# A change to a kernel

A Trainium2 kernel in Tile. Each change is traced through the code before it is run; then its result is given, and at the end why.

## The inputs

From the reference program:

~~~python
kernel_name = 'mk_gnn_resnorm_d4_gnn_r8_3fb17f'
~~~

The reference program's inputs, by name, type and shape:

~~~text
x: float32 [6250, 64]
src: int32 [206250]
dst: int32 [206250]
edge_attr_64: float32 [206250, 64]
L0_gnn_M_W: float32 [64, 128]
L0_gnn_M_b: float32 [64]
L0_gnn_U_W: float32 [64, 128]
L0_gnn_U_b: float32 [64]
L1_gnn_W1: float32 [64, 32]
L1_gnn_b1: float32 [32]
L1_gnn_W2: float32 [32, 64]
L1_gnn_b2: float32 [64]
L2_gnn_W_node: float32 [64, 64]
L2_gnn_W_edge: float32 [64, 64]
L2_gnn_attn_query: float32 [4, 16]
L2_gnn_attn_key: float32 [4, 16]
L2_gnn_attn_edge: float32 [4, 16]
L2_gnn_bias: float32 [64]
L3_gnn_W1: float32 [64, 64]
L3_gnn_b1: float32 [64]
L3_gnn_gamma1: float32 [64]
L3_gnn_beta1: float32 [64]
L3_gnn_W2: float32 [64, 64]
L3_gnn_b2: float32 [64]
L3_gnn_gamma2: float32 [64]
L3_gnn_beta2: float32 [64]
~~~

## The kernel

This version passes the check below. Parts that the changes do not touch are left out, as marked.

~~~python
from contextlib import ExitStack
import concourse.bass as bass
from concourse import mybir
from concourse.bass import ds
from concourse.masks import make_identity
from concourse._compat import with_exitstack
F32 = mybir.dt.float32
BF16 = mybir.dt.bfloat16
FP8 = mybir.dt.float8e4
I32 = mybir.dt.int32
I8 = mybir.dt.int8
AF = mybir.ActivationFunctionType
OP = mybir.AluOpType
AX = mybir.AxisListType
DVE = mybir.EngineType.DVE
PSUM = bass.MemoryType.PSUM
DRAM = bass.MemoryType.DRAM
L = 128
LF = 125
W = 128
R = 64
# ... lines 22 to 26 left out
NBC = 8
# ... lines 28 to 31 left out
def tile_gnn_resnorm(ctx: ExitStack, tc, a, out, J):
    nc = tc.nc
    x_in, src, dst, xe_in = a["x"], a["src"], a["dst"], a["edge_attr_64"]
    N, D = x_in.shape
    E = src.shape[0]
    NB = -(-N // L)
    NP = NB * L
# ... lines 39 to 43 left out
    H = a["L2_gnn_attn_query"].shape[0]
    HD = D // H
    HID = a["L1_gnn_W1"].shape[1]
    CW = D + H
# ... lines 48 to 50 left out
    const = ctx.enter_context(tc.tile_pool(name="const", bufs=1))
    keep = ctx.enter_context(tc.tile_pool(name="keep", bufs=1))
    small = ctx.enter_context(tc.tile_pool(name="small", bufs=2))
    dram = ctx.enter_context(tc.tile_pool(name="dram", bufs=1, space=DRAM))
    ps_t = ctx.enter_context(tc.tile_pool(name="ps_t", bufs=2, space=PSUM))
    ps_m = ctx.enter_context(tc.tile_pool(name="ps_m", bufs=2, space=PSUM))
    ps_a = ctx.enter_context(tc.tile_pool(name="ps_a", bufs=2, space=PSUM))
    ps_0 = ExitStack()
    sums_in = [ps_0.enter_context(tc.tile_pool(name="ps_s0", bufs=1, space=PSUM))]
    ps_c = ps_0.enter_context(tc.tile_pool(name="ps_c", bufs=1, space=PSUM))
    in_order = ExitStack()
    in_order.enter_context(tc.manual_schedule())
    def chunks(n=NBC):
        return [(b, min(n, NB - b)) for b in range(0, NB, n)]
    x = keep.tile([L, NB, D], F32, name="x")
    nc.vector.memset(x[:, NB - 1, :], 0.0)
    for b0, nb in chunks():
        if b0 + nb < NB:
            nc.sync.dma_start(x[:, b0:b0 + nb, :], x_in[b0 * L:(b0 + nb) * L, :].rearrange("(b p) c -> p b c", p=L))
        else:
            assert nb == 1
            nc.sync.dma_start(x[0:NL, b0, :], x_in[b0 * L:N, :])
# ... lines 73 to 77 left out
    def weights(name, v, eng=nc.sync):
        k, m = v.shape
# ... lines 80 to 92 left out
    def row_of(o, n, lo, f):
        nc.vector.tensor_scalar(lo, n, 7, None, op0=OP.arith_shift_right)
        nc.vector.tensor_scalar_mul(f, n, float(NB))
        nc.vector.scalar_tensor_tensor(o, lo, 1.0 - L * NB, f, op0=OP.mult, op1=OP.add)
    ident = const.tile([128, 128], F32, name="ident")
    make_identity(nc, ident)
    tab_d = dram.tile([NP, D], F32, name="tab_d")
    tabg_d = [dram.tile([NP, (HID, HID, D, D)[i]], F32, name=f"tabg_d{i}") for i in range(4)]
    tab2_d = dram.tile([NP, CW], F32, name="tab2_d")
    tabq_d = dram.tile([NP, 2 * H], F32, name="tabq_d")
    we_d = dram.tile([E, H], F32, name="we_d")
    rows_d = dram.tile([E + R, CW], F32, name="rows_d")
    hl_d = dram.tile([E + R, 2], BF16, name="hl_d")
    adj_d = dram.tile([NC, L, NB * 2 * L], FP8, name="adj_d")
    tab = keep.tile([L, NB, CW], F32, name="tab")
    acc = keep.tile([128, NP + W], F32, name="acc")
    dis = keep.tile([L, NB], F32, name="dis")
# ... lines 110 to 116 left out
    acc_v = acc[:, 0:NP].rearrange("c (b p) -> c b p", p=L)
    win = keep.tile([1, 2, S], I32, name="win")
    def bc(v, n):
        return v[:L, None, :n].to_broadcast([L, NB, n])
    def per_node(v, n):
        return v[:, :, None].to_broadcast([L, NB, n])
    def features(v, b0, nb):
        c = v.shape[-1]
        g = 128 // c
        pt = ps_t.tile([128, NBC // 2, L], F32, name="pt")
        n = -(-nb // g)
        for i in range(n):
            k = min(g, nb - i * g)
            nc.tensor.transpose(pt[0:k * c, i, :], v[:, b0 + i * g:b0 + i * g + k, :].rearrange("p b c -> p (b c)"), ident)
        vT = small.tile([128, NBC // 2, L], F32, name="vT")
        for i0, n, k in ((0, nb // g, g * c), (nb // g, 1, nb % g * c)):
            if n and k:
                nc.scalar.copy(vT[0:k, i0:i0 + n, :], pt[0:k, i0:i0 + n, :])
        return vT
    def products(vT, c, w, nb):
        g, m = w.shape[1:]
        pm = ps_m.tile([L, NBC if m <= D else NBC // 2, m], F32, name="pm")
        for i in range(-(-nb // g)):
            k = min(g, nb - i * g)
            nc.tensor.matmul(pm[:, i * g:i * g + k, :].rearrange("p b m -> p (b m)"), vT[0:k * c, i, :],
                             w[0:k * c, 0:k, :].rearrange("q b m -> q (b m)"), start=True, stop=True)
        return pm[:, 0:nb, :]
    def linear(v, w, evict):
        flying = None
        for b0, nb in chunks() + [(NB, 0)]:
            nxt = (features(v, b0, nb), b0, nb) if nb else None
            if flying:
                vT, b1, n = flying
                evict(products(vT, v.shape[-1], w, n), slice(b1, b1 + n))
            flying = nxt
    def from_acc(c, evict):
        for b0, nb in chunks(4):
            pm = ps_m.tile([L, 4, c], F32, name="pm")
            for i in range(nb):
                nc.tensor.matmul(pm[:, i, :], acc_v[0:c, b0 + i, :], ident[0:c, 0:c],
                                 start=True, stop=True)
            evict(pm[:, :nb, :], slice(b0, b0 + nb))
    def rstd(out_, in_, inv_n, eps):
        nc.vector.tensor_scalar(out_, in_, inv_n, eps, op0=OP.mult, op1=OP.add)
# ... lines 161 to 164 left out
    def norm(v, sq):
        nb = v.shape[1]
        st = small.tile([L, NBC], F32, name="st")[:, 0:nb]
        nc.vector.tensor_reduce(st, v, AX.X, OP.add)
        nc.vector.tensor_scalar_mul(st, st, 1.0 / D)
        nc.vector.tensor_sub(v, v, st[:, :, None].to_broadcast([L, nb, D]))
        nc.scalar.activation(sq, v, AF.Square)
        yield
        sv = small.tile([L, NBC], F32, name="sv")[:, 0:nb]
        nc.vector.tensor_reduce(sv, sq, AX.X, OP.add)
        nc.vector.tensor_scalar(sv, sv, 1.0 / D, LN_EPS, op0=OP.mult, op1=OP.add)
        nc.scalar.activation(sv, sv, AF.Sqrt)
        yield
        nc.vector.reciprocal(sv, sv)
        nc.vector.tensor_mul(v, v, sv[:, :, None].to_broadcast([L, nb, D]))
        yield
    def split(v, parts, rest):
        nc.scalar.copy(parts[0], v)
        yield
        nc.vector.tensor_sub(rest, v, parts[0])
        nc.scalar.copy(parts[1], rest)
        yield
        nc.vector.tensor_sub(rest, rest, parts[1])
        nc.scalar.copy(parts[2], rest)
        yield
    END = object()
    def advance(live):
        for g in live[:]:
            if next(g, END) is END:
                live.remove(g)
    def drive(gens, lag):
        gens, live, t = list(gens), [], 0
        while gens or live:
            if gens and t % lag == 0:
                live.append(gens.pop(0))
            advance(live)
# ... lines 201 to 204 left out
    pk = st0.enter_context(tc.tile_pool(name="pk", bufs=1))
# ... lines 206 to 208 left out
    ohd = st0.enter_context(tc.tile_pool(name="ohd", bufs=2))
    l0 = st0.enter_context(tc.tile_pool(name="l0", bufs=2))
    gp = st0.enter_context(tc.tile_pool(name="gp", bufs=3))
    ohp = st0.enter_context(tc.tile_pool(name="ohp", bufs=2))
    prep = ExitStack()
    pp = prep.enter_context(tc.tile_pool(name="pp", bufs=1))
# ... lines 215 to 218 left out
    def early(pool, shape, name, like, dtype):
        t = pool.tile(like, dtype, name=name)
        n = 1
        for k in shape[1:]:
            n *= k
        f = "p j w -> p (j w)"
        return (t.rearrange(f)[0:shape[0], 0:n * 4 // (2 if dtype == BF16 else 4)]).bitcast(I32)
# ... lines 226 to 234 left out
    for b0, nb in chunks() + [(NB, 0)]:
        if nb:
            flying.append((b0, nb, features(x, b0, nb)))
        if len(flying) > 1 or not nb:
            b1, n, vT = flying.pop(0)
            bs = slice(b1, b1 + n)
            nc.vector.tensor_add(tab[:, bs, 0:D], products(vT, D, m_wh, n), m_b[:L, None, :].to_broadcast([L, n, D]))
            written.append(bs)
        if len(written) > 1 or not nb:
            for bs in written[:-1] if nb else written:
                nc.scalar.dma_start(tab_v[:, bs, :], tab[:, bs, 0:D])
            written = written[-1:]
        if b0 == 0:
# ... lines 248 to 261 left out
    def ends_in(b):
        return min(S, -(-(a_block * (b + 1) + SLACK + R) // LJ)) - 1
# ... lines 264 to 266 left out
    w_bd = const.tile([128, 2, CW], F32, name="w_bd")
# ... lines 268 to 280 left out
    nc.vector.tensor_copy(ident_h, ident)
# ... lines 282 to 290 left out
    nc.vector.tensor_copy(ident_c, ident)
    stack2 = const.tile([128, D], F32, name="stack2")
    for i in range(2):
        nc.vector.tensor_copy(stack2[i * D:(i + 1) * D, :], ident[i * D:(i + 1) * D, i * D:(i + 1) * D])
    stack4 = const.tile([4 * HID, HID], F32, name="stack4")
    for i in range(4):
        h_ = slice(i * HID, (i + 1) * HID)
        nc.vector.tensor_copy(stack4[h_, :], ident[h_, h_])
    below = const.tile([128, 128], F32, name="below")
    nc.vector.tensor_scalar(below, iota, iota_p[:, 0:1], None, op0=OP.is_gt)
    zero = const.tile([R, CW], F32, name="zero")
# ... lines 302 to 305 left out
    def digits(hi, lo, n, lo_n, f):
        nc.vector.tensor_scalar(lo_n, n, 7, None, op0=OP.arith_shift_right)
        nc.vector.tensor_copy(lo, lo_n)
        nc.vector.scalar_tensor_tensor(hi, lo_n, -float(L), f, op0=OP.mult, op1=OP.add)
# ... lines 310 to 314 left out
    for i, op in enumerate((OP.min, OP.max)):
        pe = ps_t.tile([S, L], F32, name="pt")
        nc.tensor.transpose(pe, ends[:, i, :], ident[:L, :L])
# ... lines 318 to 324 left out
    for i in range(2):
        nc.tensor.transpose(pw[:, i, :], end2[:, i:i + 1], ident[:S, :S])
# ... lines 327 to 333 left out
    nc.vector.tensor_sub(dst_w, dst_w, base_b[:, :, None].to_broadcast([L, S, J]))
# ... lines 335 to 343 left out
    def gather(g, c, table, idx):
        n = idx.shape[0]
# ... lines 346 to 372 left out
    def one_hot(ohp, rel, j0, places):
        n = rel.shape[0]
        oh = ohp.tile([L, JH, W], F32, name="oh")
        nc.vector.tensor_tensor(oh[0:n], places[0:n, None, :].to_broadcast([n, JH, W]),
                                rel[:, j0:j0 + JH, None].to_broadcast([n, JH, W]), op=OP.is_equal)
        return oh
    def window_sums(pa, vals, oh, j0):
        n, c = vals.shape[0], pa.shape[0]
        for j in range(j0, j0 + JH):
            nc.tensor.matmul(pa, vals[:, j, 0:c], oh[0:n, j - j0, :], start=(j == 0), stop=(j == J - 1))
    def add_sums(pa, base):
        span = acc[0:pa.shape[0], ds(base, W)]
        nc.vector.tensor_add(span, span, pa)
    def add_window(ohp, vals, c, rel, base):
        n = rel.shape[0]
        pa = sums_in[-1].tile([c, W], F32, name="pa")
        for j0 in range(0, J, JH):
            window_sums(pa, vals[0:n], one_hot(ohp, rel, j0, iota), j0)
        add_sums(pa, base)
    def first_of(s):
        why = "a destination, and the accumulator is a window longer than the nodes"
        i = slice(s, s + 1) if isinstance(s, int) else ds(s, 1)
        return nc.values_load(win[0:1, 0, i], engines=(DVE,), min_val=0, max_val=N - 1,
                              skip_runtime_bounds_check_because=why)
    def windows(s, v, window):
# ... lines 398 to 400 left out
        i = slice(s, s + 1) if isinstance(s, int) else ds(s, 1)
# ... lines 402 to 409 left out
    def degrees(ohd, todo):
        count = ps_a.tile([L, NB], F32, name="pA")
        def products(i, o_h, o_l):
            n = of(todo[i])
            for j in range(J):
                nc.tensor.matmul(count, o_h[0:n, j, :], o_l[0:n, j, :], start=(i + j == 0),
                                 stop=(i == len(todo) - 1 and j == J - 1))
        before = None
        for i, s in enumerate(todo):
            o_h = ohd.tile([L, J, L], BF16, name="oA")
            nc.vector.tensor_tensor(o_h, iota_c[:L, None, 0:L].to_broadcast([L, J, L]),
                                    dst_h[:, s, :, None].to_broadcast([L, J, L]), op=OP.is_equal)
            o_l = ohd.tile([L, J, NB], BF16, name="oB")
            nc.vector.tensor_tensor(o_l, iota_c[:L, None, 0:NB].to_broadcast([L, J, NB]),
                                    dst_l[:, s, :, None].to_broadcast([L, J, NB]), op=OP.is_equal)
            if before:
                products(*before)
            before = i, o_h, o_l
            yield
        products(*before)
# ... lines 430 to 443 left out
        while k < NB + 1:
# ... lines 445 to 452 left out
        nc.vector.tensor_scalar(start[:, 0, :], start[:, 0, :], float(E), float(CW), op0=OP.min, op1=OP.mult)
# ... lines 454 to 456 left out
        rstd(dis, dg, 1.0, 1.0)
        yield
    def adjacency(adp, ohd):
        def fetch(c):
            slots = adp.tile([L, 2, R, 2], BF16, name="slots", bufs=3)
# ... lines 462 to 464 left out
        def turn(c, slots):
            used = adp.tile([L, 2, R], BF16, name="used")
            nc.vector.tensor_tensor(used, deg[:, 2 * c:2 * c + 2, None].to_broadcast([L, 2, R]),
                                    iota_c[:L, None, 0:R].to_broadcast([L, 2, R]), op=OP.is_gt)
            nc.vector.tensor_mul(used, used, slots[:, :, :, 0])
            pt = ps_t.tile([128, 2, 128], BF16, name="pt")
            nc.tensor.transpose(pt[:, 0, 0:L], used.rearrange("p a r -> p (a r)"), ident_h[:L, :L])
            nc.tensor.transpose(pt[:, 1, 0:L], slots[:, :, :, 1].rearrange("p a r -> p (a r)"),
                                ident_h[:L, :L])
            hlT = adp.tile([128, 2, L], BF16, name="hlT")
            nc.vector.tensor_copy(hlT, pt[:, :, 0:L])
            return hlT
        def one_hots(hlT, q0):
            o_h = ohd.tile([128, QS, L], BF16, name="oA")
            nc.vector.tensor_tensor(o_h, iota_c[:, None, 1:L + 1].to_broadcast([128, QS, L]),
                                    hlT[:, 0, q0:q0 + QS, None].to_broadcast([128, QS, L]), op=OP.is_equal)
            o_l = ohd.tile([128, QS, 2 * NB], BF16, name="oB")
            nc.vector.tensor_tensor(
                o_l, iota_2[:, None, :].to_broadcast([128, QS, 2 * NB]),
                hlT[:, 1, q0:q0 + QS, None].to_broadcast([128, QS, 2 * NB]), op=OP.is_equal)
            return o_h, o_l
        def products(c, q0, adj, o_h, o_l):
            for q1 in range(0, QS, 4):
                pA = ps_a.tile([L, 4, 2, NB], F32, name="pA")
                for q in range(4):
                    nc.tensor.matmul(pA[:, q].rearrange("p a l -> p (a l)"), o_h[:, q1 + q, :],
                                     o_l[:, q1 + q, :], start=True, stop=True)
                nc.scalar.copy(adj[:, :, :, q0 + q1:q0 + q1 + 4], pA.rearrange("p q a l -> p l a q"),
                               saturate=False)
        def check(c, q0, adj):
            above = adp.tile([L, NB, 2, QS], BF16, name="above", bufs=1)
            nc.scalar.activation(above, adj[:, :, :, q0:q0 + QS], AF.Relu, bias=less[:, 0:1],
                                 accum_out=most_a[:, (c * L + q0) // QS:(c * L + q0) // QS + 1])
            if q0 + QS == L:
                for a in range(min(2, NB - 2 * c)):
                    v = adj[:, 2 * c + a, a, :]
                    nc.vector.tensor_tensor(v, v, ident_c, op=OP.add, saturate=False)
                nc.sync.dma_start(adj_d[c].bitcast(I8), adj.rearrange("p l a q -> p (l a q)").bitcast(I8))
        slots = [fetch(0), fetch(1)]
        yield
        hlT = turn(0, slots.pop(0))
        todo = []
        for c in range(NC):
            adj = adp.tile([L, NB, 2, L], FP8, name="adj")
            if c + 2 < NC:
                slots.append(fetch(c + 2))
            for q0 in range(0, L, QS):
                oo = one_hots(hlT, q0)
                if q0 == L - 2 * QS and slots:
                    hlT_n = turn(c + 1, slots.pop(0))
                if len(todo) > 0:
                    products(*todo[-1])
                if len(todo) > 1:
                    check(*todo.pop(0)[:3])
                todo.append((c, q0, adj, *oo))
                yield
            hlT = hlT_n
        products(*todo[-1])
# ... lines 523 to 528 stand in the diff
            nc.sync.dma_start(xe[0:of(s)], edges_of(xe_in, s))
            return xe
        def fetch_g(s):
            g = gp.tile([L, J, D], F32, name="g")
            gather(g, D, tab_d, at(src_1 if s < S1 else src_sb, s))
            return g
        def edge_products(pool, todo):
            xTs, pms = [], []
            def turn():
                xe, m, k = next(todo, (None, 0, 0))
                if xe is None:
                    return
                pt = ps_t.tile([128, 3, L], F32, name="pt")
                for i in range(3):
                    nc.tensor.transpose(
                        pt[:, i, 0:m], xe[0:m, 6 * k + 2 * i:6 * k + 2 * i + 2, :].rearrange("p a c -> p (a c)"),
                        ident[:m, :m])
                xT = pool.tile([128, 3, L], F32, name="xT", bufs=3)
                nc.scalar.copy(xT[:, :, 0:m], pt[:, :, 0:m])
                xTs.append(xT[:, :, 0:m])
            def ahead():
                turn()
                if xTs:
                    xT = xTs.pop(0)
                    m = xT.shape[-1]
                    pm = ps_m.tile([L, 3, 2 * CW], F32, name="pm")
                    for i in range(3):
                        nc.tensor.matmul(pm[0:m, i, :], xT[:, i, :], w_bd_f, start=True, stop=True)
                    pms.append(pm[0:m])
            turn()
            ahead()
            return ahead, pms
        def messages(pool, s, g, products, first_time, fill=lambda k: None, then=None):
            m = of(s)
            ahead, pms = products
            we = pool.tile([L, J, H], F32, name="we")
            for k in range(J // 6):
                ahead()
                fill(k)
                pv = pms.pop(0).rearrange("p i (a c) -> p (i a) c", a=2)
                js = slice(6 * k, 6 * k + 6)
                nc.vector.tensor_add(g[0:m, js, :], g[0:m, js, :], pv[:, :, 0:D])
                if first_time:
                    nc.vector.tensor_copy(we[0:m, js, :], pv[:, :, D:CW])
                if then:
                    nc.scalar.activation(g[0:m, js, :], g[0:m, js, :], AF.Relu)
                    then(js)
            if not then:
                nc.scalar.activation(g[0:m], g[0:m], AF.Relu)
            if first_time:
                nc.sync.dma_start(edges_of(we_d, s), we[0:m])
            return g
        def last_messages(s, g, products, before):
            rel, n = at(dst_w, s), of(s)
            ohs = [one_hot(ohp, rel, j0, iota_c[:, 0:W]) for j0 in range(0, J, JH)]
            before()
            pa = sums_in[-1].tile([D, W], F32, name="pa")
            def add(js):
                for j in range(js.start, js.stop):
                    nc.tensor.matmul(pa, g[0:n, j, :], ohs[j // JH][0:n, j % JH, :], start=(j == 0), stop=(j == J - 1))
            base = first_of(s)
            messages(l0, s, g, products, True, then=add)
            add_sums(pa, base)
# ... lines 592 to 597 left out
        u_w2 = const.tile([D, D], F32, name="u_w2")
        nc.sync.dma_start(u_w2, uwT[D:2 * D, :])
        g1_w1, g1_w2 = weights("g1_w1", a["L1_gnn_W1"]), weights("g1_w2", a["L1_gnn_W2"])
        g2_wn = const.tile([128, 2, CW + H], F32, name="g2_wn")
# ... lines 602 to 607 left out
        g1_b1, g1_b2 = row("L1_gnn_b1", HID), row("L1_gnn_b2", D)
# ... lines 609 to 612 left out
        for v, at_c in ((a_k, D), (a_q, CW)):
            nc.vector.tensor_mul(wa2, wn2, v)
            nc.vector.tensor_reduce(wa4, wa2.rearrange("p (h d) -> p h d", h=H), AX.X, OP.add)
            for i in range(2):
                nc.vector.tensor_copy(g2_wn[i * D:(i + 1) * D, i, at_c:at_c + H], wa4[i * D:(i + 1) * D, :])
        nc.vector.tensor_mul(we2, we2, a_e)
        we4 = const.tile([128, H], F32, name="we4")
        nc.vector.tensor_reduce(we4, we2.rearrange("p (h d) -> p h d", h=H), AX.X, OP.add)
        for i in range(2):
            nc.vector.tensor_copy(w_bd[i * D:(i + 1) * D, i, D:CW], we4[i * D:(i + 1) * D, :])
        w_bd_f = w_bd.rearrange("p a c -> p (a c)")
        row_of(src_sb, src_i, lo_i, dig)
        prep.close()
        def x_part():
# ... lines 627 to 638 stand in the diff
                if 1 < s < S:
                    xes.append(fetch_xe(s))
                g_next = g_0 if s == 0 else fetch_g(s) if s < S else None
                if s < n_count:
                    steps = [counting] * 4
                else:
                    upto = -(-n_build * (s - n_count + 1) // (S - n_count))
                    steps, done = [building] * (upto - done), upto
                ohs = []
                def add_late():
                    nonlocal late_sum
                    if late_sum:
                        add_sums(*late_sum)
                    late_sum = None
                def fill(k):
                    if steps:
# ... lines 655 to 660 stand in the diff
                    while steps:
# ... lines 662 to 667 stand in the diff
                    pa = sums_in[-1].tile([D, W], F32, name="pa")
                    for i, oh in enumerate(ohs):
                        window_sums(pa, g, oh, i * JH)
                    late_sum = pa, first_of(s - 1)
                while steps:
                    next(steps.pop(), None)
                g = g_next
    ps_0.close()
    ps_s = ctx.enter_context(tc.tile_pool(name="ps_s", bufs=2, space=PSUM))
    sums_in.append(ps_s)
    late = ctx.enter_context(tc.tile_pool(name="late", bufs=1))
    hb = late.tile([L, NB, D], F32, name="hb")
    den = late.tile([L, NB, H], F32, name="den")
    qs = late.tile([L, NB, 2 * H], F32, name="qs")
# ... lines 682 to 703 stand in the diff
            return None, None, [t[:, :, i * c:(i + 1) * c] for i in range(3)], stack4
        t = ag.tile([L, NB, 2 * c], BF16, name=name, bufs=1)
        one = ag.tile([L, NB, c], BF16, name="one", bufs=1)
        return t, one, [t[:, :, 0:c], t[:, :, c:2 * c], one], stack2
    def load_counts(ag, k, nk, sources):
        n = sources.stop - sources.start
        adj = ag.tile([L, 2, n, 2 * L], FP8, name="adj", bufs=3)
        for i in range(nk):
            nc.sync.dma_start(adj[:, i].rearrange("p l q -> p (l q)").bitcast(I8),
                              adj_d[k + i][:, sources.start * 2 * L:sources.stop * 2 * L].bitcast(I8))
        return adj
    def by_halves(add, bs, part, one, c, sources):
        last_one = sources.stop - 1
        for b in range(bs.start, min(bs.stop, last_one)):
            add(b, slice(0, 2 * c), part, b == sources.start, False)
        for b in range(bs.start, bs.stop):
            add(b, slice(b % 2 * c, b % 2 * c + c), one, False, False)
        if bs.stop == sources.stop:
            add(last_one, slice(0, 2 * c), part, False, True)
    def aggregate(ag, three, c, post, aside=lambda k: None, made=(), lag=2, bank=None,
                  loaded={}, sources=slice(0, NB), others=None):
        part, one, parts, stack = three
        m = 128
        live = []
        last_loads = {}
        def sums(pa, bs):
            nb = bs.stop - bs.start
            sa = ag.tile([m, 4 * L], F32, name="sa")
            pa = pa.rearrange("m a q -> m (a q)")[:, 0:nb * L]
            if others is None:
                nc.scalar.copy(sa[:, 0:nb * L], pa)
            else:
                nc.vector.tensor_add(sa[:, 0:nb * L], others[:, bs.start * L:bs.stop * L], pa)
            yield
            pm = ps_m.tile([L, 4, c], F32, name="pm")
# ... lines 739 to 741 left out
            yield from post(pm[:, 0:nb, :], bs)
        ks = list(range(0, NC, 2))
        for k in [k for k in ks if k in loaded] + [k for k in ks if k not in loaded]:
# ... lines 745 to 747 left out
            if k in loaded:
                adj = loaded[k]
            else:
                adj = load_counts(ag, k, nk, sources)
# ... lines 752 to 754 left out
            pa = bank if first_group and bank is not None else ps_a.tile([m, 2, 2 * L], F32, name="pA")
            steps, per_step = 0, 18 if part is None else 6
            def add(b, ps, t, start, stop):
                nonlocal steps
                nc.tensor.matmul(pa[ps, 0:nk, 0:w], t[:, b, :], adj[:, 0:nk, b - sources.start, 0:w],
                                 start=start, stop=stop)
                steps += 1
                if steps % per_step == 0:
                    advance(live)
            def add_blocks(bs):
                if part is None:
                    for n in range(3 * bs.start, 3 * bs.stop):
                        q = n % 4
                        add(n // 3, slice(q * c, q * c + c), parts[n % 3], n < 4, n >= 3 * NB - 4)
                    return
                by_halves(add, bs, part, one, c, sources)
            def followed(g, bs):
                yield from g
# ... lines 773 to 777 left out
            live.append(sums(pa, slice(2 * k, 2 * k + nb)))
            aside(k)
        while live:
            advance(live)
        return last_loads
    groups = [slice(b, b + n) for b, n in chunks(4)]
    def general(t_d, v, c, o, post):
        to_dram(t_d, v, c)
        nc.vector.memset(acc[0:c, :], 0.0)
        def one(s):
            g = ag.tile([L, J, c], F32, name="g", bufs=1)
            gather(g, c, t_d, row_of_edges(ag, src, s))
            windows(s, g, lambda v, rel, base: add_window(ag, v, c, rel, base))
        all_supertiles(one)
        from_acc(c, lambda pm, bs: nc.vector.tensor_add(o[:, bs, :], pm, v[:, bs, 0:c]))
        for bs in groups:
            for _ in post(o[:, bs, :], bs):
# ... lines 795 to 813 stand in the diff
        nc.vector.tensor_add(o, o, by_column(g1_b1, bs))
        nc.vector.scalar_tensor_tensor(h_2[:, bs, :], o, 0.0, by_node(dis, bs, HID), op0=OP.max, op1=OP.mult)
        yield from split(h_2[:, bs, :], [p[:, bs, :] for p in three_2[2]], o)
    def attention_table(v, bs):
        nb = bs.stop - bs.start
        nc.vector.tensor_mul(h_1[:, bs, :], v, by_node(dis, bs, HID))
        yield
        vT = features(h_1, bs.start, nb)
        yield
        pm = products(vT, HID, g1_w2, nb)
        yield
        nc.vector.tensor_add(acc_x[:, bs, :], pm, x[:, bs, :])
        yield from norm(acc_x[:, bs, :], squares(nb))
        vT = features(acc_x, bs.start, nb)
        yield
        pm = products(vT, D, g2_wn, nb)
        yield
        nc.scalar.copy(tab[:, bs, :], pm[:, :, 0:CW])
        nc.scalar.copy(qs[:, bs, 0:H], pm[:, :, CW:CW + H])
        yield
        nc.scalar.dma_start(tab2_d.rearrange("(p b) c -> p b c", p=L)[:, bs, :], tab[:, bs, :])
# ... lines 835 to 843 stand in the diff
        nc.vector.scalar_tensor_tensor(x, acc_x, 2.0, bc(g2_b, D), op0=OP.mult, op1=OP.add)
    residual2()
    def after(bs):
        nb = bs.stop - bs.start
        d = den[:, bs, :]
        nc.vector.tensor_scalar_max(d, d, 1.0 / BIG)
        nc.vector.reciprocal(d, d)
        v, o = x[:, bs, :], hb[:, bs, :].rearrange("p b (h d) -> p b h d", h=H)
        nc.vector.tensor_mul(o, o, d[:, :, :, None].to_broadcast([L, nb, H, HD]))
        nc.vector.tensor_add(v, v, hb[:, bs, :])
        yield from norm(v, tab[:, bs, 0:D])
        vT = features(x, bs.start, nb)
        yield
        pm = products(vT, D, g3_w[0], nb)
        yield
        nc.vector.tensor_mul(tab[:, bs, 0:D], pm, by_node(dis, bs, D))
    groups2 = groups[:-2] + [slice(groups[-2].start, NB)]
    q_c = ps_s.tile([L, NB, H], F32, name="pa")
# ... lines 862 to 864 left out
    with tc.tile_pool(name="gp2", bufs=4) as gp, tc.tile_pool(name="l2", bufs=4) as l2, \
            tc.tile_pool(name="beside", bufs=2) as bp:
        def sums_beside(bs):
            t = bp.tile([L, 4, 3 * D], BF16, name="parts")
            yield from split(tab[:, bs, 0:D], [t[:, :, i * D:(i + 1) * D] for i in range(3)], hb[:, bs, :])
            flying = before = None
            for k in list(range(0, NC, 2)) + [NC, NC]:
# ... lines 872 to 880 left out
                if flying:
                    k, nk, adj = flying
                    nb = min(2 * nk, NB - 2 * k)
                    pm = ps_m.tile([2 * D, 2, 2 * L], F32, name="pm")
                    def add(b, ps, v, start, stop):
                        b, w = b - bs.start, nb * L // nk
                        nc.tensor.matmul(pm[ps, 0:nk, 0:w], v[:, b, :], adj[:, 0:nk, b, 0:w], start=start, stop=stop)
                    by_halves(add, bs, t[:, :, 0:2 * D], t[:, :, 2 * D:3 * D], D, bs)
# ... lines 889 to 891 left out
        def step_beside(n):
            for _ in range(n):
                if beside and next(beside[0], END) is END:
                    beside.pop(0)
        def fetch2(s):
            we = gp.tile([L, J, H], F32, name="we")
            nc.scalar.dma_start(we[0:of(s)], edges_of(we_d, s))
            g = gp.tile([L, J, CW], F32, name="g")
            gather(g, CW, tab2_d, at(src_sb, s))
            return we, g
        def put(s, we, g):
            n = of(s)
            nc.vector.tensor_add(g[0:n, :, D:CW], g[0:n, :, D:CW], we[0:n])
            nc.sync.dma_start(edges_of(rows_d, s), g[0:n])
        def fetch_runs(b):
            rows = l2.tile([L, R, CW], F32, name="rows", bufs=3)
            s = ends_in(b)
# ... lines 909 to 911 left out
        def attention(b, rows):
            cap = l2.tile([L, R], F32, name="cap", bufs=2)
            nc.vector.tensor_scalar(cap, iota[:, 0:R], deg_m[:, b:b + 1], -BIG, op0=OP.subtract, op1=OP.mult)
            pA = ps_a.tile([L, 2, R, H], F32, name="pA")
            lg, ex = pA[:, 0], pA[:, 1]
            nc.vector.tensor_add(lg, rows[:, :, D:CW], q_c[:, b:b + 1, :].to_broadcast([L, R, H]))
            same = l2.tile([L, R, H], F32, name="same", bufs=2)
            nc.scalar.copy(same, lg)
            nc.vector.scalar_tensor_tensor(lg, same, SLOPE, lg, op0=OP.mult, op1=OP.max)
            nc.vector.tensor_tensor(lg, lg, cap[:, :, None].to_broadcast([L, R, H]), op=OP.min)
# ... lines 922 to 924 left out
            nc.vector.tensor_sub(lg, lg, mx.to_broadcast([L, R, H]))
            nc.scalar.activation(ex, lg, AF.Exp)
            hn = rows[:, :, 0:D].rearrange("p r (h d) -> p r h d", h=H)
            nc.vector.tensor_mul(hn, hn, ex[:, :, :, None].to_broadcast([L, R, H, HD]))
            nc.vector.tensor_reduce(den[:, b, :], ex.rearrange("p r h -> p h r"), AX.X, OP.add)
            if b < NB - 3:
                nc.vector.tensor_reduce(hb[:, b, :], rows[:, :, 0:D].rearrange("p r c -> p c r"), AX.X, OP.add)
                return None
            pm = ps_m.tile([L, 4, D], F32, name="pm")
            for r in range(0, R, 4):
                nc.tensor.matmul(pm, ident, rows[:, r:r + 4, 0:D], start=(r == 0), stop=(r + 4 == R))
            return b, pm
        def attentions(fetched):
            before = None
            for d in fetched + [None]:
                nxt = attention(*d) if d else None
                if before:
                    b, pm = before
                    nc.vector.tensor_reduce(hb[:, b, :], pm.rearrange("p r c -> p c r"), AX.X, OP.add)
                before = nxt
            for b, _ in fetched:
                if b + 1 == groups2[len(after_done)].stop:
                    after_done.append(b)
                    bs = groups2[len(after_done) - 1]
                    for _ in after(bs):
                        pass
                    if bs.stop < NB:
                        beside.append(sums_beside(bs))
        after_done, beside = [], []
        flying, fetched, b = None, [], 0
        for s in range(S + 2):
# ... lines 956 to 962 left out
            while b < NB and ends_in(b) <= s - 1:
                fetched.append((b, fetch_runs(b)))
# ... lines 965 to 967 left out
        while b < NB or fetched:
# ... lines 969 to 971 left out
        while beside:
            step_beside(1)
    def general_attention(l2):
        def max_window(t, rel, base):
            n = rel.shape[0]
            lm = l2.tile([L, H, W], F32, name="lm")
            part = l2.tile([L, H, W], F32, name="part")
            for j0 in range(0, J, JH):
                oh = one_hot(l2, rel, j0, iota)
                nc.vector.tensor_scalar(oh[0:n], oh[0:n], 2 * BIG, -BIG, op0=OP.mult, op1=OP.add)
                to = part if j0 else lm
                for h in range(H):
                    mk = l2.tile([L, JH, W], F32, name="mk")
                    nc.vector.tensor_tensor(mk[0:n], oh[0:n],
                                            t[0:n, j0:j0 + JH, h:h + 1].to_broadcast([n, JH, W]), op=OP.min)
                    nc.vector.tensor_reduce(to[0:n, h, :], mk[0:n].rearrange("p j w -> p w j"), AX.X, OP.max)
# ... lines 988 to 990 left out
            for h in range(H):
                nc.tensor.transpose(pt[:, h, 0:n], lm[0:n, h, :], ident[0:n, 0:n])
            sm = l2.tile([W, H], F32, name="sm")
            nc.vector.tensor_reduce(sm, pt[:, :, 0:n], AX.X, OP.max)
            px = ps_a.tile([H, W], F32, name="pA")
            nc.tensor.transpose(px, sm, ident[:W, :W])
# ... lines 997 to 999 left out
        def scores(s):
            n = of(s)
            g = l2.tile([L, J, CW], F32, name="g")
            gather(g, CW, tab2_d, row_of_edges(l2, src, s))
            t = l2.tile([L, J, H], F32, name="t")
            nc.sync.dma_start(t[0:n], edges_of(we_d, s))
            nc.vector.tensor_add(g[0:n, :, D:CW], g[0:n, :, D:CW], t[0:n])
            nc.sync.dma_start(edges_of(rows_d, s), g[0:n])
            nc.vector.tensor_copy(t[0:n], g[0:n, :, D:CW])
# ... lines 1009 to 1013 left out
        nc.vector.memset(acc[0:CW, :], 0.0)
        def sums(s):
            n = of(s)
            g = l2.tile([L, J, CW], F32, name="g")
# ... lines 1018 to 1021 left out
            nc.vector.tensor_add(lg, g[0:n, :, D:CW], qd[0:n, :, 0:H])
            leaky(lg, lg)
            nc.vector.tensor_sub(lg, lg, qd[0:n, :, H:2 * H])
            nc.scalar.activation(g[0:n, :, D:CW], lg, AF.Exp)
            hn = g[0:n, :, 0:D].rearrange("p j (h d) -> p j h d", h=H)
            nc.vector.tensor_mul(hn, hn, g[0:n, :, D:CW, None].to_broadcast([n, J, H, HD]))
            windows(s, g, lambda v, rel, base: add_window(l2, v, CW, rel, base))
        all_supertiles(sums)
        def sums_of(pm, bs):
            nc.scalar.copy(hb[:, bs, :], pm[:, :, 0:D])
            nc.scalar.copy(den[:, bs, :], pm[:, :, D:CW])
        from_acc(CW, sums_of)
    def tiles3():
        return [ag.tile(shape, F32, name=name, bufs=1) for name, shape in (
            ("stat", [L, 2, D]), ("shift", [L, 2, D]), ("by_feature", [128, 2]))]
    def sums_for(bias, both):
        def post(v, bs):
            h = hb[:, bs, :]
            first_one, nb = bs.start == 0, bs.stop - bs.start
            nc.vector.tensor_mul(h, v, by_node(dis, bs, D))
            if first_one:
                nc.vector.tensor_add(h, h, by_column(bias, bs))
                pm = ps_m.tile([L, 4, D], F32, name="pm")
                nc.tensor.matmul(pm, ones, h, start=True, stop=True)
                yield
                nc.vector.tensor_reduce(shift[:, 0, :], pm.rearrange("p b c -> p c b"), AX.X, OP.add)
                nc.vector.tensor_scalar_mul(shift[:, 0, :], shift[:, 0, :], -1.0 / (4 * L))
                nc.vector.tensor_add(shift[:, 1, :], shift[:, 0, :], bias[:L, :])
            nc.vector.tensor_add(h, h, by_column(shift[:, 0 if first_one else 1, :], bs))
# ... lines 1051 to 1054 left out
            sq = ag.tile([L, 4, D], F32, name="sq")[:, 0:nb, :]
            nc.scalar.activation(sq, h, AF.Square)
# ... lines 1057 to 1059 left out
            nc.vector.tensor_add(both[0:n, 1, 0:nb, :], both[0:n, 1, 0:nb, :], sq[0:n])
            if bs.stop == NB:
                nc.vector.tensor_reduce(stat, both.rearrange("p i b c -> p i c b"), AX.X, OP.add)
                pm = ps_m.tile([L, 2, D], F32, name="pm")
# ... lines 1064 to 1066 left out
    def scale_of(gamma, beta):
        m2 = ag.tile([L, D], F32, name="m2")
# ... lines 1069 to 1079 left out
    def normed(v, b0, nb):
        pt = ps_t.tile([128, NBC // 2, L], F32, name="pt")
        n = -(-nb // 2)
        for i in range(n):
            k = min(2, nb - i * 2)
            nc.tensor.transpose(pt[0:k * D, i, :], v[:, b0 + i * 2:b0 + i * 2 + k, :].rearrange("p b c -> p (b c)"),
                                ident)
        k = min(2, nb) * D
        vT = small.tile([128, NBC // 2, L], F32, name="vT")
        t = vT[0:k, :n, :]
# ... lines 1090 to 1093 left out
        return vT
    def last(b0, nb):
        bs = slice(b0, b0 + nb)
        vT = yield from normed(hb, b0, nb)
        pm = products(vT, D, ident.rearrange("p (a c) -> p a c", a=2), nb)
# ... lines 1099 to 1101 left out
        yield from norm(v, ag.tile([L, NBC, D], F32, name="sq")[:, 0:nb, :])
        if bs.stop < NB:
            nc.sync.dma_start(out[b0 * L:bs.stop * L, :].rearrange("(b p) c -> p b c", p=L), v)
        else:
            assert nb == 1
            nc.sync.dma_start(out[b0 * L:N, :], x[0:NL, b0, :])
    blocks = [slice(b, b + n) for b, n in chunks()]
    ag3 = ExitStack()
    ag = ag3.enter_context(tc.tile_pool(name="ag3", bufs=2))
    three = three_parts(ag, D, "three")
    stat, shift, by_feature = tiles3()
    both = ag.tile([L, 2, 4, D], F32, name="both", bufs=1)
    for i in range(2):
        bias, gamma, beta = bn_p[i]
        if i == 0:
            bs = groups2[-1]
            made = [(split(tab[:, bs, 0:D], [p[:, bs, :] for p in three[2]], hb[:, bs, :]), bs)]
            aggregate(ag, three, D, sums_for(bias, both), made=made, lag=1, sources=bs, others=acc)
        else:
            made = [(scaled_parts(hb, D, g3_w[1], bs, normed, three[2]), bs) for bs in blocks]
            aggregate(ag, three, D, sums_for(bias, both), made=made, lag=2)
        scale_of(gamma, beta)
    drive((last(*c) for c in chunks()), 2)
# ... lines 1125 to 1132 left out
    nc.tensor.transpose(pbad, bad1, ident[:L, :L])
    bad_i = keep.tile([1, 1], I32, name="bad_i")
    nc.vector.tensor_reduce(bad_i, pbad, AX.X, OP.max)
    n_bad = nc.values_load(bad_i[0:1, 0:1], min_val=0, max_val=1,
                           skip_runtime_bounds_check_because="it is 0 or 1 by its making")
    with tc.For_i(0, n_bad, 1), tc.tile_pool(name="gen", bufs=2) as ag:
        for b0, nb in chunks():
            if b0 + nb < NB:
                nc.sync.dma_start(x[:, b0:b0 + nb, :], x_in[b0 * L:(b0 + nb) * L, :].rearrange("(b p) c -> p b c", p=L))
            else:
                nc.vector.memset(x[:, b0, :], 0.0)
                nc.sync.dma_start(x[0:NL, b0, :], x_in[b0 * L:N, :])
        nc.vector.memset(acc[0:D, :], 0.0)
        x_part()
        def message_sums(s):
            xe = ag.tile([L, J, D], F32, name="xe", bufs=1)
            nc.sync.dma_start(xe[0:of(s)], edges_of(xe_in, s))
            g = ag.tile([L, J, D], F32, name="g", bufs=1)
            gather(g, D, tab_d, row_of_edges(ag, src, s))
            edge_p = edge_products(ag, iter([(xe, of(s), k) for k in range(J // 6)]))
            windows(s, messages(ag, s, g, edge_p, False), lambda v, rel, base: add_window(ag, v, D, rel, base))
        all_supertiles(message_sums)
        three_1, three_2 = three_parts(ag, HID, "three"), three_parts(ag, HID, "three2")
        drive((update(*c) for c in chunks()), 2)
        general(tabg_d[0], tab, HID, h_1, between)
        nc.vector.tensor_add(x, x, bc(g1_b2, D))
        general(tabg_d[1], h_2, HID, h_1, attention_table)
        residual2()
        with tc.tile_pool(name="l2s", bufs=1) as l2:
            general_attention(l2)
        for bs in groups2:
            for _ in after(bs):
                pass
        three = three_parts(ag, D, "three3")
        stat, shift, by_feature = tiles3()
        both = acc[:, NB * D:(NB + 8) * D].rearrange("p (i b c) -> p i b c", i=2, b=4)
        for i in range(2):
            bias, gamma, beta = bn_p[i]
            if i == 1:
                drive((scaled_parts(hb, D, g3_w[1], bs, normed, three[2]) for bs in blocks), 2)
            general(tabg_d[2 + i], tab, D, hb, sums_for(bias, both))
            scale_of(gamma, beta)
        drive((last(*c) for c in chunks()), 2)
# ... lines 1176 to 1182 left out
def kernel(**inputs):
# ... lines 1184 to 1186 left out
    from concourse.bass_utils import run_bass_kernel_spmd as _run
# ... lines 1188 to 1192 left out
    for name, v in laid.items():
        arrays[f"in_{name}_dram"] = v
        args[name] = nc.dram_tensor(f"in_{name}_dram", v.shape, mybir.dt.from_np(v.dtype), kind="ExternalInput").ap()
    out = nc.dram_tensor("out_0_dram", laid["x"].shape, F32, kind="ExternalOutput").ap()
# ... lines 1197 to 1200 left out
~~~

## The check

Each version is built for the chip and then run in the instruction-level simulator with its race detector on. The run must end, and the outputs must be finite and agree with the reference within bounds. A version can fail by a data race, a semaphore race, a deadlock, NaN or inf, wrong values, a read of memory that it has not written, or a refusal by the build. The simulator fills memory that was never written with NaN and refuses most reads of bytes that still belong to an earlier tile. Tile gives a tile its slot at its first write; tiles of one tag take their slots in the order in which the code first writes them, while other ready work may be reordered; a deadlock over slots is found when the kernel is built.

## Change 1, to the kernel above

~~~diff
--- before.py
+++ after.py
@@ -523,6 +523,36 @@
         for d in todo:
             check(*d[:3])
         yield
+    def by_node(v, bs, n):
+        return v[:, bs, None].to_broadcast([L, bs.stop - bs.start, n])
+    def by_column(v, bs):
+        return v[:L, None, :].to_broadcast([L, bs.stop - bs.start, v.shape[-1]])
+    def turning(v, b0, nb):
+        vT = features(v, b0, nb)
+        yield
+        return vT
+    def scaled_parts(v, c, w, bs, turn, parts, to=None, rest=None):
+        nb = bs.stop - bs.start
+        vT = yield from turn(v, bs.start, nb)
+        pm = products(vT, v.shape[-1], w, nb)
+        yield
+        if to is None:
+            to = tab[:, bs, 0:c]
+            rest = hb_f[:, bs.start * c:bs.stop * c].rearrange("p (b c) -> p b c", c=c)
+        nc.vector.tensor_mul(to, pm, by_node(dis, bs, c))
+        yield from split(to, [p[:, bs, :] for p in parts], rest)
+    def update(b0, nb, own=None):
+        bs = slice(b0, b0 + nb)
+        pu = ps_a.tile([L, NBC, D], F32, name="pA")
+        nc.tensor.matmul(pu[:, 0:nb, :], ident, tab[:, bs, 0:D], start=True, stop=False)
+        for i in range(nb):
+            nc.tensor.matmul(pu[:, i, :], acc_v[0:D, b0 + i, :], u_w2, start=False, stop=(i == nb - 1))
+        yield
+        nc.vector.scalar_tensor_tensor(x[:, bs, :], pu[:, 0:nb, :], 0.0, x[:, bs, :], op0=OP.max, op1=OP.add)
+        sq = (own or ag).tile([L, NBC, D], F32, name="sq")[:, 0:nb, :]
+        yield from norm(x[:, bs, :], sq)
+        to, rest = (own.tile([L, NBC, HID], F32, name=name)[:, 0:nb, :] if own else None for name in ("to", "rest"))
+        yield from scaled_parts(x, HID, g1_w1, bs, turning, three_1[2], to, rest)
     with st0:
         def fetch_xe(s):
             xe = l0.tile([L, J, D], F32, name="xe")
@@ -627,12 +657,18 @@
             linear(x, u_w1, lambda pm, bs: nc.vector.tensor_add(
                 tab[:, bs, 0:D], pm, u_b[:L, None, :].to_broadcast([L, bs.stop - bs.start, D])))
         x_part()
+        tab_h = tab.rearrange("p b c -> p (b c)").bitcast(BF16).rearrange("p (b c) -> p b c", c=2 * CW)
+        three_1 = None, None, [tab_h[:, :, i * HID:(i + 1) * HID] for i in range(3)], stack4
+        n_early = NB - 5
+        early_groups = [(b, min(NBC, n_early - b)) for b in range(0, n_early, NBC)]
         with ExitStack() as st1:
             adp = st1.enter_context(tc.tile_pool(name="adp", bufs=2))
             counting = degrees(ohd, list(range(S)))
             building = adjacency(adp, ohd)
             n_count = -(-S // 4) + 1
             n_build = NC * L // QS + 2
+            own = st1.enter_context(tc.tile_pool(name="own", bufs=1))
+            updating = []
             edge_p = edge_products(l0, ((xes[s], of(s), k) for s in range(S) for k in range(J // 6)))
             g, done, late_sum = None, 0, None
             for s in range(S + 1):
@@ -655,6 +691,11 @@
                         next(steps.pop(), None)
                     if k == 1:
                         add_late()
+                    if k > 1:
+                        if early_groups and s > n_count + 1 and ends_in(sum(early_groups[0]) - 1) <= s - 2 \
+                                and not updating:
+                            updating.append(update(*early_groups.pop(0), own))
+                        advance(updating)
                     if k >= J // 6 - 2:
                         ohs.append(one_hot(ohp, at(dst_w, s - 1), len(ohs) * JH, iota_c[:, 0:W]))
                 if s == S:
@@ -662,6 +703,10 @@
                         next(steps.pop(), None)
                     for _ in building:
                         pass
+                    while early_groups or updating:
+                        if not updating:
+                            updating.append(update(*early_groups.pop(0), own))
+                        advance(updating)
                     last_messages(s - 1, g, edge_p, add_late)
                 elif s:
                     messages(l0, s - 1, g, edge_p, True, fill)
@@ -682,22 +727,6 @@
     acc_x = acc[:, 0:NB * D].rearrange("p (b c) -> p b c", c=D)
     hb_f = hb.rearrange("p b c -> p (b c)")
     h_1, h_2 = (hb_f[:, i * NB * HID:(i + 1) * NB * HID].rearrange("p (b c) -> p b c", c=HID) for i in range(2))
-    def by_node(v, bs, n):
-        return v[:, bs, None].to_broadcast([L, bs.stop - bs.start, n])
-    def by_column(v, bs):
-        return v[:L, None, :].to_broadcast([L, bs.stop - bs.start, v.shape[-1]])
-    def turning(v, b0, nb):
-        vT = features(v, b0, nb)
-        yield
-        return vT
-    def scaled_parts(v, c, w, bs, turn, parts):
-        nb = bs.stop - bs.start
-        vT = yield from turn(v, bs.start, nb)
-        pm = products(vT, v.shape[-1], w, nb)
-        yield
-        nc.vector.tensor_mul(tab[:, bs, 0:c], pm, by_node(dis, bs, c))
-        yield from split(tab[:, bs, 0:c], [p[:, bs, :] for p in parts], hb_f[:, bs.start * c:bs.stop * c].rearrange(
-            "p (b c) -> p b c", c=c))
     def three_parts(ag, c, name):
         if 4 * c == 128:
             t = ag.tile([L, NB, 3 * c], BF16, name=name, bufs=1)
@@ -795,19 +824,9 @@
                 pass
     ag1 = ExitStack()
     ag = ag1.enter_context(tc.tile_pool(name="ag", bufs=2))
-    three_1, three_2 = three_parts(ag, HID, "three"), three_parts(ag, HID, "three2")
+    three_2 = three_parts(ag, HID, "three2")
     def squares(nb):
         return ag.tile([L, NBC, D], F32, name="sq")[:, 0:nb, :]
-    def update(b0, nb):
-        bs = slice(b0, b0 + nb)
-        pu = ps_a.tile([L, NBC, D], F32, name="pA")
-        nc.tensor.matmul(pu[:, 0:nb, :], ident, tab[:, bs, 0:D], start=True, stop=False)
-        for i in range(nb):
-            nc.tensor.matmul(pu[:, i, :], acc_v[0:D, b0 + i, :], u_w2, start=False, stop=(i == nb - 1))
-        yield
-        nc.vector.scalar_tensor_tensor(x[:, bs, :], pu[:, 0:nb, :], 0.0, x[:, bs, :], op0=OP.max, op1=OP.add)
-        yield from norm(x[:, bs, :], squares(nb))
-        yield from scaled_parts(x, HID, g1_w1, bs, turning, three_1[2])
     def between(v, bs):
         o = h_1[:, bs, :]
         nc.vector.tensor_mul(o, v, by_node(dis, bs, HID))
@@ -835,9 +854,9 @@
     def aside(k):
         if k == 4:
             nc.vector.tensor_add(x, x, bc(g1_b2, D))
-    loaded = aggregate(ag, three_1, HID, between, aside,
-                       [(update(b, n), slice(b, b + n)) for b, n in chunks()],
-                       bank=ps_s.tile([4 * HID, 2, 2 * L], F32, name="pa"))
+    for _ in update(n_early, NB - n_early, ag):
+        pass
+    loaded = aggregate(ag, three_1, HID, between, aside)
     aggregate(ag, three_2, HID, attention_table, loaded=loaded)
     ag1.close()
     def residual2():
~~~

### Trace

1. The hunks in diff order.
 - Hunk 1 moves `by_node`, `by_column`, `turning`, `scaled_parts` and `update` above `with st0:`. `scaled_parts` gains `to`/`rest`. `update` gains `own` and takes `sq`, `to`, `rest` from it.
 - Hunk 2 makes `three_1` a BF16 view `tab_h` of `tab`, with `n_early = NB - 5`, `early_groups`, pool `own` (bufs=1) and `updating`.
 - Hunk 3 starts and advances updates in `fill` for k > 1. This touches tags `pA` (ps_a), `pt` (ps_t), `pm` (ps_m) and `vT` (small).
 - Hunk 4 drains updates at s == S.
 - Hunk 5 removes the old definitions of `by_node`, `by_column`, `turning` and `scaled_parts`.
 - Hunk 6 makes only `three_2` from `ag`.
 - Hunk 7 runs the last update alone, and `aggregate` loses `made` and `bank`.

2. Names. Could the early `update` touch `ag` or `hb_f` before either exists? `(own or ag)` stops at `own`. `to` is not None, so the `hb_f` line is skipped. `u_w2`, `g1_w1` and `stack4` are assigned before `x_part()`. The late call passes `ag`, which exists by then. In the fallback `own` is None, and `tab` and `hb_f` serve as before, with `three_1` rebound by `three_parts`. The names resolve.

3. Do the view's parts fit in a tab row? A row has CW = D+H fp32, or 2*CW bf16. With `stack4` as [4*HID, HID] on 128 partitions HID is 32, and `stack2` gives D = 64. Three parts use 96 bf16, which is 48 words and less than D. `update` first reads `tab[:, bs, 0:D]` in the PE matmul into `pu`. Several steps later `split(to, ...)` writes the parts of the same blocks. The source of the split is `to` in `own`, not `tab`, so nothing is overwritten while it is still needed. The tail update uses ag's `to` in the same way. No fault in values here.

4. Is `acc` complete for an early block? Window s-2 is added by `add_late()` at k == 1 of iteration s. The update starts at k > 1 with `ends_in(last) <= s - 2`. For a group ending at block 7, every supertile through `ends_in(7)` is therefore already added in program order. Tile orders the dynamic `acc[.., ds(base, W)]` accesses against the reads of `acc_v`. `dis` comes from `counting`, which takes 4 steps for each s < n_count, with n_count = ceil(S/4)+1. The guard `s > n_count + 1` lies behind that. The middle lines of `degrees` are left out, but `rstd(dis, ...)` precedes its last yield.

5. PSUM accumulation of `pu`. It is [L, 8, 64] fp32, which is 2048 bytes or one bank. start=True comes once over the block range, then per-block matmuls add onto it. No other start falls in that bank, because `pA` tiles get another slot. The Trainium skill's PSUM page says that a `first_mm` clears bits over the whole bank, and here it is the first matmul only. This is sound.

6. ps_a slots. `pu` is held over one yield, from the matmuls in one `fill` to `scalar_tensor_tensor` in the next. In between, the building step's `products` writes QS/4 `pA` tiles, each freed by its scalar copy. With bufs=2, `pu` keeps one slot and those tiles take the other in turn. `count` is dead by then. This fits as long as slots come from a free pool.

7. ps_m slots, bufs=2, tag `pm`. `edge_products` runs `turn()` and `ahead()` at the start, so pms = [pm0].
 - `messages`, k=0: `ahead()` gives pms = [pm0, pm1]. `fill(0)` runs, and only then does `pms.pop(0)` let `tensor_add` and `tensor_copy` consume pm0.
 - k=1: `ahead()` writes pm2 while pm1 is live, then `fill(1)`.
 - At every `fill(k)`, pm_k and pm_{k+1} are therefore both live, and both slots are taken. The iterator runs over all s, so this also holds across supertiles.

8. What does the update put inside `fill`? Its advances are:
 - (1) `pu` matmuls;
 - (2) max-add, mean and square;
 - (3) variance and sqrt;
 - (4) scale;
 - (5) `features`;
 - (6) `pm = products(...)` and a yield;
 - (7) `nc.vector.tensor_mul(to, pm, ...)`.

 Advance 6 falls in a `fill(k)` with k > 1, so it first-writes a third `pm` while pm_k and pm_{k+1} hold both slots. The releaser of pm_k, `nc.vector.tensor_add(g[0:m, js, :], ..., pv[:, :, 0:D])`, is written after that `fill`. This loop is under `tc.manual_schedule()`, entered as `in_order`. If that order is one order over all engines, the matmul can never be placed.

9. Would order per engine alone save it? The update's matmul then blocks PE until Vector reaches the add of pm_k. Vector has only one_hot work before it, so this first stall resolves. Next comes `ahead()` at k+1, whose pm_{k+2} needs a slot while pm_{k+1} and the update's pm are live. Its possible releasers are `tensor_mul(to, pm)` at the end of `fill(k+1)` and the add of pm_{k+1} after it. PE waits there in order.

10. Vector's queue ahead of those releasers, in `fill(k+1)`, is the building step.
 - On most steps it is `one_hots`, whose oA/oB slots were freed by products of an earlier step, already ahead on PE. That resolves.
 - On a step with `q0 == L - 2 * QS`, `turn(...)` emits `nc.vector.tensor_copy(hlT, pt...)`. It waits on transposes queued on PE behind pm_{k+2}. PE waits on Vector and Vector waits on PE.
 - On a step whose `check` has `q0 + QS == L`, the vector add on `adj` follows the scalar Relu that reads `adj`. The Relu stands in the scalar queue behind copies of `pA` tiles whose matmuls are behind pm_{k+2}. The same cycle closes.

 So two steps of each adjacency turn close it even with order per engine.

11. Does the early path run at all? The group ending at block 7 meets `ends_in(7) <= s - 2` once s passes n_count + 1, well before s == S for the early groups. Only the drain at s == S has one live `pm`, and there the third tile would fit.

12. Other places. The `own` pool adds 2048 + 1024 + 1024 bytes, and the total cannot be formed from the printed lines. ps_t tiles are copied out at once by Scalar. `vT` has two slots and is read by the next advance; no other `small` vT is written inside st1. Without `bank`, the first aggregate group takes a ps_a slot, and no `pu` competes any more.

13. Weighing. Values, names, the aliasing in `tab` and the completeness of `acc` hold. The weak spot is the third live `pm` against `ps_m` bufs=2 inside `fill`. It is certain under one program order and reachable under order per engine. It would show as a slot deadlock at build. The remaining doubt is how the manual schedule treats the waiting first write. The forecast is a deadlock.

Verdict before the run: it deadlocks (chance of passing: 36 in 100).

### Result

The version deadlocked.

~~~text
DeadlockException: Deadlock detected!
Tile pm_6863 (needed by I-6864, InstMatmult from kernel.py::586) is waiting for a slot of tag 'pm' (without tag= or offset=, a tile's tag is its name) of pool 'ps_m' (bufs=2); all of that tag's slots are held by pm_6633, pm_6820.
Tile g_7450 (needed by I-7453, InstDMACopy from kernel.py::347) is waiting for a slot of tag 'g' (without tag= or offset=, a tile's tag is its name) of pool 'gp' (bufs=3); all of that tag's slots are held by g_6308, g_6680, g_7047.
If the tiles on a line above must be live at the same time, raise bufs= for their tag or give some of them another tag.
  line 1216, in kernel: with _tile.TileContext(nc) as tc:
~~~

## Trying a fix

Steps 8 to 10 found this. The tile that waits, pm_6863, is written by `ahead()`; its holders pm_6633 and pm_6820 fill `ps_m` (bufs=2), likely the early update's product and one edge product. The waiting g_7450 is likely downstream. The early product needs another tag.

~~~diff
--- before.py
+++ after.py
@@ -134,7 +134,7 @@
                 nc.scalar.copy(vT[0:k, i0:i0 + n, :], pt[0:k, i0:i0 + n, :])
         return vT
-    def products(vT, c, w, nb):
+    def products(vT, c, w, nb, pool=ps_m, name="pm"):
         g, m = w.shape[1:]
-        pm = ps_m.tile([L, NBC if m <= D else NBC // 2, m], F32, name="pm")
+        pm = pool.tile([L, NBC if m <= D else NBC // 2, m], F32, name=name)
         for i in range(-(-nb // g)):
             k = min(g, nb - i * g)
@@ -535,5 +535,5 @@
         nb = bs.stop - bs.start
         vT = yield from turn(v, bs.start, nb)
-        pm = products(vT, v.shape[-1], w, nb)
+        pm = products(vT, v.shape[-1], w, nb, *(() if to is None else (ps_a, "pA")))
         yield
         if to is None:
~~~

Edge products again have `ps_m` to themselves. In `ps_a` the update's `pu` is released before its product is written, so it holds one slot; each adjacency `pA` is followed by its copy and can pass through the other. Every releaser then precedes the next request in program order. No PSUM bank is added. Faults behind this deadlock stay unproven; a pass is more likely than not. Chance of passing: 70 in 100.

The patched version passed the check.

The run confirms that the early product was what overfilled `ps_m`; it does not show which tile pm_6633 was, and the patched version was not run on a chip. The patch cures the fault and keeps every early update. It gives up overlap in `ps_a`: while the product waits across a yield, adjacency's `pA` tiles share one slot. The try's "Every releaser then precedes the next request in program order" is too strong: the release of `pu` and that of the product come after requests of adjacency, which need only the other slot. The tail update takes `ps_a` too, without needing to.

## Why change 1 failed

The deciding rule comes from the message and the code: under a manual schedule, when all slots of a tag are held, a request must not stand in an engine's queue ahead of work that every release of a slot needs. Before the change only edge products used `pm` in this loop, and each `ahead()` followed the adds and copies that freed all but one of them. Which Vector instruction stalled is not printed.

On a chip. The build stops while the instructions are being ordered, so no program exists and nothing reaches a chip.

The trace in hindsight. The trace's forecast was right. Steps 7 and 10 decided it.

Step 9 is false in "`tensor_mul(to, pm)` at the end of `fill(k+1)`" as a general account: after the last k the next advance is in `fill(2)` of the following supertile, because `advance(updating)` runs only for k > 1. The tile numbers point to that case: pm_6633 precedes g_6680, the next supertile's gather.

Step 6 is open to the same gap in "from the matmuls in one `fill` to `scalar_tensor_tensor` in the next": an update that starts in the last `fill` of a supertile, which depends on `J`, a value not printed, would hold `pu` until `fill(2)` of the following one. Its free-pool assumption is one that the patched version also leans on, and that version passed.

Step 12 is false in "ps_t tiles are copied out at once by Scalar": adjacency's `pt` is copied by `nc.vector.tensor_copy(hlT, pt[:, :, 0:L])`.

Step 8 is false in naming the `tensor_add` as the releaser of pm_k, and step 9 follows it: `first_time` is True in this loop, so `nc.vector.tensor_copy(we[0:m, js, :], pv[:, :, D:CW])` reads the tile after the add. It too is a Vector instruction after that `fill`, so the cycle stands.

The first result settles step 8's doubt. The waiter is the tile of `ahead()`, so the update's matmul was placed and order per engine applies. That the stall falls on one of step 10's two adjacency steps remains likely.

To carry over. When a generator that allocates a pool tile is interleaved into a software-pipelined loop under a manual schedule, count the live tiles of that tag at the exact call point, and follow each yield to its next advance across the loop's end, with the per-engine queue ahead of every release.
